# A change to a kernel

A Trainium2 kernel in raw Bass. Each change is traced through the code before it is run; then its result is given, and at the end why.

## The inputs

From the reference program:

~~~python
kernel_name = 'mk_perceiver_d1_seqx_r4_20a85d'
~~~

The reference program's inputs, by name, type and shape:

~~~text
x: float32 [8, 64, 256]
ctx_768: float32 [8, 1601, 192]
mask_BxS2_bk0: bool [8, 1601]
L0_xattn_ln_x_g: float32 [192]
L0_xattn_ln_x_b: float32 [192]
L0_xattn_ln_l_g: float32 [256]
L0_xattn_ln_l_b: float32 [256]
L0_xattn_qn_g: float32 [64]
L0_xattn_kn_g: float32 [64]
L0_xattn_Wq: float32 [256, 256]
L0_xattn_Wkv: float32 [512, 192]
L0_xattn_Wlkv: float32 [512, 256]
L0_xattn_Wo: float32 [256, 256]
L0_xattn_bo: float32 [256]
L0_attn_mu0: float32 [256]
L0_attn_W_x0: float32 [160, 256]
L0_attn_W_x2: float32 [256, 160]
L0_attn_x_bias: float32 [5, 256]
L0_attn_W_r: float32 [128, 256]
L0_attn_W_w1: float32 [64, 256]
L0_attn_W_w2: float32 [128, 64]
L0_attn_b_w2: float32 [128]
L0_attn_W_k: float32 [128, 256]
L0_attn_W_v: float32 [256, 256]
L0_attn_W_g: float32 [256, 256]
L0_attn_bonus: float32 [4, 32]
L0_attn_gn_weight: float32 [256]
L0_attn_gn_bias: float32 [256]
L0_attn_W_o: float32 [256, 256]
L0_ffn_gate_w: float32 [16, 256]
L0_ffn_e_bias: float32 [16]
L0_ffn_gate_proj: float32 [16, 128, 256]
L0_ffn_up_proj: float32 [16, 128, 256]
L0_ffn_down_proj: float32 [16, 256, 128]
L0_ffn_shared_gate_w: float32 [128, 256]
L0_ffn_shared_up_w: float32 [128, 256]
L0_ffn_shared_down_w: float32 [256, 128]
~~~

## The kernel

This version passes the check below. Parts that the changes do not touch are left out, as marked.

~~~python
from contextlib import ExitStack
import numpy as np
import concourse.bass as bass
from concourse import mybir
F32 = mybir.dt.float32
F32R = mybir.dt.float32r
BF16 = mybir.dt.bfloat16
U8 = mybir.dt.uint8
I32 = mybir.dt.int32
ALU = mybir.AluOpType
ACT = mybir.ActivationFunctionType
AX = mybir.AxisListType
P = 128
B, T, D = 8, 64, 256
S, DC = 1601, 192
H, DH = 4, 64
NT = B * T // P
HALF = DC // 2
W = HALF + 1
ROW = DC + 1
# ... lines 21 to 25 left out
NPAIR = H // 2
ROWS = W + 1
NE, INTER, TOPK, TOPG, NGRP = 16, 128, 4, 2, 4
LEVELS = 6
# ... lines 30 to 33 left out
def constants():
# ... lines 35 to 37 left out
    sums = np.zeros((P, LEVELS, P), np.float32)
    pick = np.zeros((P, LEVELS, P // 2), np.int32)
    for lv in range(LEVELS):
# ... lines 41 to 54 left out
def build(nc, a, out):
    x_dram = a["x"].rearrange("b t d -> (b t) d").rearrange("(i p) d -> p i d", p=P)
    out_dram = out.rearrange("b t d -> (b t) d").rearrange("(i p) d -> p i d", p=P)
    with ExitStack() as ctx:
# ... lines 59 to 62 left out
        bank = ctx.enter_context(nc.psum_tensor("bank", [P, 8, 512], F32))
        ps = [bank[:, i, :] for i in range(8)]
# ... lines 65 to 79 left out
        ident = sb("ident", [P, P])
        sums = sb("sums", [P, LEVELS, P])
        pick = sb("pick", [P, LEVELS, P // 2], I32)
# ... lines 83 to 91 left out
        before = sb("before", [P, NE * NE])
# ... lines 93 to 104 left out
        wo = sb("wo", [P, 2, D])
# ... lines 106 to 139 left out
        xn, wkv_raw, wq, wlkv, qk, _ = carve(at_temp, (P, NT, D), (HALF, 2, 2 * D), (P, 2, D), (P, 2, 2 * D), (P, 2, NT, D))
# ... lines 141 to 156 left out
        ysb, olat, yT, diag, mbc, row_max_part, _ = carve(0, (P, NPAIR, ROW), (P, NPAIR, P), (W, 2, NPAIR, P), (P, NPAIR, P), (P, D), (P, D), of=side)
        wt, xpb, fe, _ = carve(0, (65, B * T), (32, B * T), (P, 12, NT, NE), of=side)
# ... lines 159 to 163 left out
        aT, _ = carve(at_mixed, (P, NT, H, P))
        sil0, sil1, inter0, inter1, at_pw = carve(at_mixed, *[(P, B * T)] * 4)
        sil, inter = [sil0, sil1], [inter0, inter1]
        pw, _ = carve(at_pw, (P, 2, NT * NE * NE))
        pw = [pw[:, k].rearrange("p (i a b) -> p i a b", i=NT, a=NE) for k in range(2)]
        *tmix, at = carve(at_tmix, *[(P, B * T)] * 2)
        on, _ = carve(at_tmix - 2 * 2 * B * T, (P, NT, D))
        rblk1, _ = carve(at_tmix, (P, NT, H, P // 2))
        xpa, rT, rkT, ew, vn, sgT, ex, ruk, rblk0, at = carve(
            at, (P, B * T), (P, B * T), (P, B * T), (P, NT, 128), (P, NT, D), (P, 2, B * T), (P, LEVELS, B * T), (P, B * T), (P, NT, H, P // 2))
        rblk = [rblk0, rblk1]
        acc = ex[:, 0:2, :].rearrange("p a (i d) -> p (a i) d", d=D)
# ... lines 176 to 182 left out
        ctx_in = [[sem(f"ctx_in{i}_{k}") for k in range(2)] for i in range(4)]; ctxT_in = [sem(f"ctxT_in{i}") for i in range(2)]; sd_in = [sem(f"sd_in{i}") for i in range(2)]
# ... lines 184 to 203 left out
        res_mm = sem("res_mm"); res_add = sem("res_add")
        d_ready = sem("d_ready"); xx_ready = sem("xx_ready"); xp_mm = sem("xp_mm"); xp_act = sem("xp_act")
        wx2_zero = sem("wx2_zero"); wx2_in = sem("wx2_in"); mu_mm = sem("mu_mm"); mu_use = sem("mu_use"); mixed_even = sem("mixed_even"); mixed_odd = sem("mixed_odd")
        r_mm = sem("r_mm"); r_evac = sem("r_evac"); kk_mm = sem("kk_mm"); kk_evac = sem("kk_evac")
        w1_mm = sem("w1_mm"); w1_act = sem("w1_act"); w2_mm = sem("w2_mm"); w2_act = sem("w2_act")
        v_mm = sem("v_mm"); v_evac = sem("v_evac"); g_mm = sem("g_mm"); g_act = sem("g_act")
        e_mm = sem("e_mm"); e_act = sem("e_act"); ruk_ready = sem("ruk_ready"); dc_mm = sem("dc_mm")
        wv_centred = sem("wv_centred"); r_block = sem("r_block"); dc_evac = sem("dc_evac"); vd_ready = sem("vd_ready"); a_zero = sem("a_zero"); left_ready = sem("left_ready"); right_ready = sem("right_ready"); r_zero = sem("r_zero"); a_mm = sem("a_mm"); a_pick = sem("a_pick")
# ... lines 212 to 247 left out
        def _(sp):
# ... lines 249 to 265 left out
            for dst, src in ((ident[:], a["c_ident"]), (cols[:], a["v_cols"]), (lnx[:], a["v_lnx"])):
# ... lines 267 to 279 left out
            for b in range(B):
# ... lines 281 to 294 left out
                if b == 0:
                    for dst, src in (
                        (wo[:], a["t_Wo"].rearrange("(c p) n -> p c n", p=P)),
# ... lines 298 to 333 left out
        def _(pool):
# ... lines 335 to 353 left out
            def context_scales(b, part):
# ... lines 355 to 360 left out
                then(pool.tensor_scalar(cguard[:, k, of], cve[:, k, of], 1e-16, None, ALU.mult))
                if b and part == 0:
                    pool.wait_ge(sdT_mm, b)
                pool.tensor_tensor(csd[:, of], cve[:, k, of], crs[:, k, of], ALU.mult).then_inc(ctx_ready, 1)
            def mask_bias():
                pool.wait_ge(mask_in_sem, 16)
                pool.tensor_scalar(mask_flat[:], mask_in[:], 1.0, -MASKED, ALU.subtract, ALU.mult).then_inc(mask_ready, 1)
            def latent_rms(half):
                pool.wait_ge(lat_ss, 4 * (half + 1))
                of_half = lambda v: v[:].rearrange("p (j x) -> p j x", j=2)[:, :, 2 * H * half:2 * H * (half + 1)]
                then(pool.tensor_scalar(of_half(qkr), of_half(qkss), 1.0 / DH, 1e-16, ALU.mult, ALU.max))
                pool.tensor_tensor(of_half(qkr), of_half(qkr), neg_half[:, 0:4 * H].rearrange("p (j x) -> p j x", j=2), ALU.pow).then_inc(lat_r, 1)
            def split_rest(n):
                b, g = divmod(n, NG)
                pool.wait_ge(xs_split, n + 1)
                k = 256 if g < NG - 1 else TAIL
                pool.tensor_tensor(xs_low[n % 3][:, :, 0:k], ctxT[b % 2][:, :, 256 * g:256 * g + k], xs_high[n % 3][:, :, 0:k].bitcast(F32), ALU.subtract).then_inc(xs_rest, 1)
            def key_scales(n):
                pool.wait_ge(k_ss, n + 1)
                r, k = shape(n)
                pool.tensor_tensor(kr[0:r, n % 2, 0:k], kg_[0:r, n % 2, 0:k], neg_half[0:r, 0:4 * k].rearrange("p (t h) -> p t h", h=H), ALU.pow).then_inc(k_r, 1)
            mask_bias()
            rstd(0)
            rstd(1)
            then(pool.memset(wx2a[:], 0.0))
            context_scales(0, 0)
            context_scales(0, 1)
            latent_rms(0)
            latent_rms(1)
            split_rest(0)
            split_rest(1)
            for u in range(groups):
                b, g = divmod(u, NG)
                if u + 2 < groups:
                    split_rest(u + 2)
                if g == 2 and b + 1 < B:
                    context_scales(b + 1, 1)
                key_scales(u)
                if g == 0 and b + 1 < B:
                    context_scales(b + 1, 0)
                if u == 0:
                    pool.wait_ge(fold_mm, 4)
                    pool.wait_ge(vlat_mm, 2)
                    pool.wait_ge(lat_nT, 4)
                    for i in (2, 3):
                        last = pool.memset(xh[i][:, :, DC:DC + 1], 1.0)
                    last.then_inc(wx2_zero, 1)
                if u == 6 * NG + 1:
                    rstd(2)
            rstd(3)
            pool.wait_ge(o_evac, 2 * B)
            pool.wait_ge(ln_rstd, 4)
            then(pool.memset(wt[64:65, :], 1.0))
            pool.memset(rblk[0], 0.0).then_inc(r_zero, 1)
            pool.wait_ge(r_zero, 1)
            for k, i in enumerate(ORDER):
                pool.wait_ge(mu_use, 2 * k + 2)
                pool.tensor_tensor(mixed[i][:, 1, :], tmix[1][:], xT[:, 1, :], ALU.add).then_inc(mixed_odd, 1)
                pool.wait_ge(mixed_odd, k + 1)
                if k == 3:
                    pool.wait_ge(r_mm, 1)
                    pool.wait_ge(w1_mm, 1)
                    pool.memset(aT.rearrange("p i h t -> p (i h t)"), 0.0).then_inc(a_zero, 1)
# ... lines 424 to 429 stand in the diff
            pool.tensor_tensor(vd.rearrange("p i (h d) -> p (i h) d", h=H), vn.rearrange("p i (h d) -> p (i h) d", h=H),
                               dcoef[:].rearrange("p i h -> p (i h)").unsqueeze(2).broadcast_to([P, NT * H, DH]), ALU.mult).then_inc(vd_ready, 1)
            def gate_up_low(e):
                pool.wait_ge(gu_high, e + 1)
                pool.tensor_tensor(gu_part[e % 2][1].rearrange("p a b -> p (a b)"), experts[:, e, 0:512], gu_part[e % 2][0].rearrange("p a b -> p (a b)").bitcast(F32), ALU.subtract).then_inc(gu_low, 1)
# ... lines 435 to 450 stand in the diff
                if e + 1 < NE + 1:
                    down_low(e + 1)
        @block.tensor
# ... lines 454 to 459 stand in the diff
            def weight_sums():
                pe.wait_ge(pool_const, 1)
                pe.wait_ge(wkv_scaled, 1)
                for c in range(2):
                    mm(ps[4][0:HALF, :], ones[0:HALF, 0:HALF], wkv[0:HALF, c, :], c == 0, c == 1)
                for c in range(2):
                    last = mm(ps[5][0:1, :], lnx_b[:, c:c + 1], wkv_raw[:, c, :], c == 0, c == 1)
                last.then_inc(wkv_sums, 1)
            def turn_latents():
                pe.wait_ge(ln_out, 2 * NT)
                for i in range(NT):
                    for c in range(2):
                        last = nc.tensor.transpose(ps[c][:, i * P:(i + 1) * P], big[:, i, c * P:(c + 1) * P], ident[:])
                last.then_inc(tok_T, 1)
            def latent_queries(i):
                pe.wait_ge(tok_T_evac, 2)
                pe.wait_ge(lat_in, LATENT)
                to = ps[LATENT_BANK[i]]
                for c in range(2):
                    mm(to[:, 0:D], xT[:, c, i * P:(i + 1) * P], wq[:, c, :], c == 0, c == 1)
                for c in range(2):
                    last = mm(to[:, D:2 * D], xT[:, c, i * P:(i + 1) * P], wlkv[:, c, 0:D], c == 0, c == 1)
                last.then_inc(lat_mm, 1)
            def latent_values(k):
                for i in (2 * k, 2 * k + 1):
                    for c in range(2):
                        last = mm(ps[k][:, (i % 2) * D:(i % 2 + 1) * D], xT[:, c, i * P:(i + 1) * P], wlkv[:, c, D:2 * D], c == 0, c == 1)
                last.then_inc(vlat_mm, 1)
            def turn_queries():
                pe.wait_ge(lat_n, 2)
                for j in range(2):
                    for pair in range(NPAIR):
                        for i in range(NT):
                            last = nc.tensor.transpose(ps[LATENT_BANK[2 * j + pair]][:, i * P:(i + 1) * P], qk[:, j, i, pair * P:(pair + 1) * P], ident[:])
                        last.then_inc(lat_nT, 1)
            def turn_key_weights():
                pe.wait_ge(wkv_ready, 3)
                for pair in range(NPAIR):
                    for c in range(2):
                        last = nc.tensor.transpose(ps[4][:, pair * 194 + c * HALF:pair * 194 + c * HALF + HEIGHT[c]],
                                                   wkv[0:HEIGHT[c], c, pair * P:(pair + 1) * P], ident[0:HEIGHT[c], 0:HEIGHT[c]])
                last.then_inc(wkT_mm, 1)
            def turn_sd(b):
                pe.wait_ge(ctx_ready, 2 * (b + 1))
                if b == 1:
                    pe.wait_ge(ls_evac, 1)
                elif b:
                    pe.wait_ge(mbc_evac, b - 1)
                to = misc if b else ps[5]
                nc.tensor.transpose(to[0:FULL + 1, 0:P], csd[:], ident[:]).then_inc(sdT_mm, 1)
            def fold_queries():
                pe.wait_ge(wkT_evac, 1)
                pe.wait_ge(lat_nT_evac, 1)
                pe.wait_ge(sdT_evac, 1)
                for pair in range(NPAIR):
                    for c in range(2):
                        mm(ps[FOLD_BANK[2 * pair + c]][0:HEIGHT[c], :], wkT[:, pair, c * HALF:c * HALF + HEIGHT[c]], qb[:, pair:pair + 4 * NPAIR:NPAIR, :]).then_inc(fold_mm, 1)
            def refold_queries(b):
# ... lines 518 to 521 left out
                for c in range(2):
                    for pair in range(NPAIR):
                        last = mm(misc[0:HEIGHT[c], (2 * c + pair) * P:(2 * c + pair + 1) * P], wkT[:, pair, c * HALF:c * HALF + HEIGHT[c]], qb[:, b * NPAIR + pair, :])
                last.then_inc(refold_mm, 1)
            def keys(n):
# ... lines 527 to 540 left out
                for i, t in enumerate(tiles(g)):
                    for s, (x_, w_) in enumerate(((xs_high, 0), (xs_low, 0), (xs_high, 1))):
                        for c in range(2):
                            d = DEPTH[c]
                            last = mm(bank[0:rows(t), key_banks(n) + i, :], x_[n % 3][0:d, c, i * P:i * P + rows(t)],
                                      keyq[0:d, c, w_, 0:slot + 1:slot, :], s == 0 and c == 0, s == 2 and c == 1)
                last.then_inc(k_mm, 1)
            def latent_scores(b):
                if b == 0:
                    pe.wait_ge(lat_kT_evac, 1)
                for pair in range(NPAIR):
                    last = mm(spare_bank(b)[lat_rows(b), pair * P:(pair + 1) * P], klT[:, pair, b * T:(b + 1) * T], qb[:, b * NPAIR + pair, :])
                last.then_inc(ls_mm, 1)
            def turn_max(b):
# ... lines 555 to 563 left out
                for pair in range(NPAIR):
                    last = nc.tensor.transpose(misc[:, pair * P:(pair + 1) * P], row_max_part[:, pair * P:(pair + 1) * P], ident[:])
                last.then_inc(maxT_mm, 1)
            def spread_max(b):
                pe.wait_ge(max_diag, b + 1)
                mm(misc[:, 0:D], ones[:], diag[:].rearrange("p j k -> p (j k)")).then_inc(mbc_mm, 1)
            def context_sum(m):
# ... lines 571 to 574 left out
                for t in tiles(g):
                    r = rows(t)
                    for pair in range(NPAIR):
                        last = mm(y_bank[:, pair * D:pair * D + ROW], sn[b % 2][0:r, t, pair * P:(pair + 1) * P], xh[b % 4][0:r, t, :],
                           t == 0 and pair == 0, False, shared=True)
                last.then_inc(y_part, 1)
                if g == NG - 1:
                    for pair in range(NPAIR):
                        last = mm(y_bank[:, pair * D + ROW:pair * D + ROW + 1], lat_tile(b)[:, pair * P:(pair + 1) * P], ones[lat_rows(b), 0:1],
                                  False, pair == NPAIR - 1, shared=True)
                    last.then_inc(y_mm, 1)
            def latent_out(b):
# ... lines 587 to 592 left out
                for pair in range(NPAIR):
                    last = mm(misc[:, pair * P:(pair + 1) * P], lat_tile(b)[:, pair * P:(pair + 1) * P], vlat[lat_rows(b), b // 2, pair * P:(pair + 1) * P])
                last.then_inc(olat_mm, 1)
            def turn_sum(b):
# ... lines 597 to 600 left out
                for c in range(2):
                    for pair in range(NPAIR):
                        last = nc.tensor.transpose(misc[0:HEIGHT[c], (2 * c + pair) * P:(2 * c + pair + 1) * P], ysb[:, pair, c * HALF:c * HALF + HEIGHT[c]], ident[:])
                last.then_inc(yT_mm, 1)
            def head_out(b):
                pe.wait_ge(yT_evac, 2 * (b + 1))
                for pair in range(NPAIR):
                    to = misc[:, pair * P:(pair + 1) * P]
                    v = slice(D + pair * P, D + (pair + 1) * P)
                    mm(to, wkv[0:HALF, 0, v], yT[0:HALF, 0, pair, :], True, False)
                    mm(to, wkv[0:W, 1, v], yT[0:W, 1, pair, :], False, False)
                    last = mm(to, olat[:, pair, :], ident[:], False, True)
                last.then_inc(o_mm, 1)
            def project(i, to):
# ... lines 615 to 617 left out
                for c in range(NPAIR):
                    mm(to, oT[:, c, i * P:(i + 1) * P], wo[:, c, :], c == 0, False)
                last = mm(to, ones_row, bo[:], False, True)
                if i % 2:
                    last.then_inc(res_mm, 1)
            def turn_tokens(k, to):
                pe.wait_ge(ln_out, normed(2 + k))
                for i in (2 * (k % 2), 2 * (k % 2) + 1):
                    for c in range(2):
                        last = nc.tensor.transpose(to[:, c * 2 * P + (i % 2) * P:c * 2 * P + (i % 2 + 1) * P], big[:, i, c * P:(c + 1) * P], ident[:])
                last.then_inc(tok_T, 1)
            def first_rates(half):
                part = slice(half * 2 * P, (half + 1) * 2 * P)
                pe.wait_ge(xx_ready, 2 * (half + 1))
                for c in range(2):
                    mm(ps[2 * half][:, 0:2 * P], wx0[:, c, 0:P], mixed[0][:, c, part], c == 0, c == 1)
                for c in range(2):
                    last = mm(ps[2 * half + 1][0:32, 0:2 * P], wx0[:, c, P:160], mixed[0][:, c, part], c == 0, c == 1)
                last.then_inc(xp_mm, 1)
            weight_sums()
            turn_latents()
            for i in range(NT):
                latent_queries(i)
            turn_key_weights()
            latent_values(0)
            latent_values(1)
            turn_sd(0)
            turn_queries()
            fold_queries()
            for u in range(steps):
                b, g = divmod(u, NG)
                if u < groups:
                    keys(u)
                if g == 0 and b < B:
                    latent_scores(b)
                if g == 0 and 2 <= b <= 5:
                    refold_queries(b + 2)
                if g == 0 and b == 6:
                    project(0, misc[:, 0:D])
                    project(1, misc[:, D:2 * D])
                if g == 0 and b == B:
                    project(2, ps[5][:, 0:D])
                if g == 3 and b + 1 < B:
                    turn_sd(b + 1)
                if g == 5 and 2 <= b <= B + 1:
                    turn_sum(b - 2)
                if g == 6 and 2 <= b <= B + 1:
                    head_out(b - 2)
                if 0 <= u - SUM < groups:
                    context_sum(u - SUM)
                if g == 1 and 1 <= b <= B:
                    turn_max(b - 1)
                if g == 2 and 1 <= b <= B:
                    spread_max(b - 1)
                if g == 3 and 2 <= b <= B + 1:
                    latent_out(b - 2)
                if g == 4 and b == 7:
                    pe.wait_ge(olat_evac, 6)
# ... lines 676 to 682 stand in the diff
                i = ORDER[k]
                for c in range(2):
                    s = 2 * k + c
                    if s >= 4:
                        pe.wait_ge(mu_use, s - 3)
                    if i < 4:
                        mm(ps[s % 4][:], wx2a[:, i, c * P:(c + 1) * P], xpa[:]).then_inc(mu_mm, 1)
                    else:
                        mm(ps[s % 4][:], wx2b[:, c * P:(c + 1) * P], xpb[:]).then_inc(mu_mm, 1)
            def wait_mixed(k):
                pe.wait_ge(mixed_even, k + 1)
                pe.wait_ge(mixed_odd, k + 1)
            pe.wait_ge(wx2_in, 4 * 16)
            rates(0)
            rates(1)
            wait_mixed(0)
            for c in range(2):
                last = mm(ps[5][0:64, :], ww1[:, c, :], mixed[1][:, c, :], c == 0, c == 1)
            last.then_inc(w1_mm, 1)
            rates(2)
            wait_mixed(1)
            for c in range(2):
                last = mm(ps[4][:], wr[:, c, :], mixed[0][:, c, :], c == 0, c == 1)
            last.then_inc(r_mm, 1)
            rates(3)
            pe.wait_ge(w1_act, 1)
            for i in range(NT):
                last = mm(ps[7][:, i * P:(i + 1) * P], wt[:, i * P:(i + 1) * P], ww2[:])
            last.then_inc(w2_mm, 1)
            wait_mixed(2)
            for c in range(2):
                last = mm(ps[6][:], wk[:, c, :], mixed[2][:, c, :], c == 0, c == 1)
            last.then_inc(kk_mm, 1)
            rates(4)
            pe.wait_ge(w2_act, 1)
            pe.wait_ge(r_evac, 1)
            pe.wait_ge(kk_evac, 1)
            for half in range(2):
                first, last_lv = (1, 3) if half == 0 else (3, 6)
                for i in range(NT):
                    s = NT * half + i
                    if s >= 4:
                        pe.wait_ge(e_act, s - 3)
                    mm(ps[4 + s % 4][:, 0:(last_lv - first) * P], ew[:, i, :], sums[:, first:last_lv, :].rearrange("p l n -> p (l n)")).then_inc(e_mm, 1)
            pe.wait_ge(mu_use, 10)
            pe.wait_ge(ruk_ready, 1)
            for i in range(NT):
                last = mm(ps[3][:, 4 * i:4 * i + 4], ruk[:, i * P:(i + 1) * P], headsel[:])
            last.then_inc(dc_mm, 1)
            def values(k):
                wait_mixed(3)
                pe.wait_ge(wv_centred, 1)
                for i in (2 * k, 2 * k + 1):
                    for c in range(2):
                        last = mm(ps[k][:, (i % 2) * D:(i % 2 + 1) * D], mixed[3][:, c, i * P:(i + 1) * P], wv[:, c, :], c == 0, c == 1)
                last.then_inc(v_mm, 1)
            def gates(k):
                wait_mixed(4)
                if k == 1:
                    pe.wait_ge(dc_evac, 1)
                for c in range(2):
                    last = mm(ps[2 + k][:], wg[:, c, k * P:(k + 1) * P], mixed[4][:, c, :], c == 0, c == 1)
                last.then_inc(g_mm, 1)
            def weights(lv):
                if lv == 0:
                    pe.wait_ge(e_act, 2 * NT)
                if lv >= 2:
                    pe.wait_ge(a_pick, lv - 1)
                if lv:
                    pe.wait_ge(left_ready, lv)
                    pe.wait_ge(right_ready, lv)
                else:
                    pe.wait_ge(r_block, 1)
                for i in range(NT):
                    last = mm(ps[4 + 2 * (lv % 2) + i // 2][:, (i % 2) * 2 * P:(i % 2 + 1) * 2 * P], (ex[:, lv, :] if lv else rkT)[:, i * P:(i + 1) * P],
                              rblk[lv % 2][:, i].rearrange("p h q -> p (h q)"))
                last.then_inc(a_mm, 1)
            def own_values(half):
                pe.wait_ge(vd_ready, 1)
                pe.wait_ge(a_pick, LEVELS - 1)
                for i in (2 * half, 2 * half + 1):
                    mm(ps[4 + half][:, (i % 2) * D:(i % 2 + 1) * D], ident[:], vd[:, i, :], i % 2 == 0, False, shared=True)
            def weigh(half):
                pe.wait_ge(a_pick, LEVELS)
                for i in (2 * half, 2 * half + 1):
                    for h in range(H):
                        last = mm(ps[4 + half][:, (i % 2) * D + h * DH:(i % 2) * D + (h + 1) * DH], aT[:, i, h, :], vn[:, i, h * DH:(h + 1) * DH],
                                  False, i % 2 == 1 and h == H - 1, shared=True)
                last.then_inc(av_mm, 1)
            def turn_gated(half):
                pe.wait_ge(o_gated, half + 1)
                for i in (2 * half, 2 * half + 1):
                    for c in range(2):
                        last = nc.tensor.transpose(ps[6 + half][:, c * 2 * P + (i % 2) * P:c * 2 * P + (i % 2 + 1) * P], on[:, i, c * P:(c + 1) * P], ident[:])
                last.then_inc(oT2_mm, 1)
            def project_mixer(half):
                pe.wait_ge(oT2_ready, half + 1)
                pe.wait_ge(g_act, 2)
                for i in (2 * half, 2 * half + 1):
                    for c in range(2):
                        last = mm(ps[2 + half][:, (i % 2) * D:(i % 2 + 1) * D], oT2[:, c, i * P:(i + 1) * P], wo2[:, c, :], c == 0, c == 1)
                last.then_inc(res_mm, 1)
            values(0)
            for lv in range(LEVELS):
                weights(lv)
                if lv == 0:
                    values(1)
                if lv in (1, 2):
                    gates(lv - 1)
            own_values(0)
# ... lines 793 to 802 stand in the diff
                pe.wait_ge(tok_T_evac, 5 + half)
                for i in (2 * half, 2 * half + 1):
                    for c in range(2):
                        last = mm(ps[6][:, i * NE:(i + 1) * NE], xT[:, c, i * P:(i + 1) * P], gatew[:, c, :], c == 0, c == 1)
# ... lines 807 to 812 stand in the diff
            pe.wait_ge(res_add, 4)
            PASSES = ((0, 0), (1, 0), (0, 1))
            def down(e):
                pe.wait_ge(inter_low, e + 1)
                pe.wait_ge(ed_low, e + 1)
                for i in range(NT):
                    if e >= 2 and i % 2 == 0:
                        pe.wait_ge(acc_done, (e - 2) * NT + i + 2)
                    for s, (x_, w_) in enumerate(PASSES):
                        last = mm(ps[4 + 2 * (e % 2) + i // 2][:, (i % 2) * D:(i % 2 + 1) * D], inter_part[x_][:, i * P:(i + 1) * P], down_part[e % 2][w_], s == 0, s == 2)
                    if i % 2:
                        last.then_inc(down_mm, 1)
            for e in range(NE + 1):
                if e >= 2:
                    pe.wait_ge(inter_ready, e - 1)
                pe.wait_ge(gu_low, e + 1)
                for j in range(2):
                    for s, (x_, w_) in enumerate(PASSES):
                        for c in range(2):
                            last = mm(ps[2 * (e % 2) + j][:], gu_part[e % 2][w_][:, j, c * INTER:(c + 1) * INTER], x_part[x_][:, c, :], s == 0 and c == 0, s == 2 and c == 1)
                    last.then_inc(gu_mm, 1)
                if e >= 1:
                    down(e - 1)
            down(NE)
        @block.scalar
        def _(act):
            A = nc.scalar.activation
            def evac_latents():
                act.wait_ge(setup_in, SETUP)
                act.wait_ge(tok_T, 1)
                for c in range(2):
                    A(xT[:, c, :], ps[c][:], ACT.Identity, bias=lnl_b[:, c:c + 1], scale=lnl_g[:, c:c + 1]).then_inc(tok_T_evac, 1)
            def square_latents(i):
                act.wait_ge(lat_mm, i + 1)
                A(kn_sq(i), ps[(2, 3, 6, 7)[i]][:], ACT.Square).then_inc(lat_sq, 1)
            def evac_values(k):
                act.wait_ge(vlat_mm, k + 1)
                A(vlat[:, 2 * k:2 * k + 2, :].rearrange("p i d -> p (i d)"), ps[k][:], ACT.Copy).then_inc(vlat_evac, 1)
            def evac_queries():
                act.wait_ge(qkg_ready, 1)
                for pair in range(NPAIR):
                    act.wait_ge(lat_nT, pair + 1)
                    for h in range(2):
                        part = slice(h * DH, (h + 1) * DH)
                        last = A(qb[part, pair::NPAIR, h * T:(h + 1) * T], ps[2 + pair][part, :].rearrange("p (b t) -> p b t", b=B), ACT.Copy,
                                 scale=qkg[part, 0:1])
                last.then_inc(lat_nT_evac, 1)
            HEIGHT = (HALF, W)
            def fold_high_part(j):
                pair, c = divmod(j, 2)
                act.wait_ge(fold_mm, j + 1)
                A(keyq[0:HEIGHT[c], c, 0, 1:5, pair * P:(pair + 1) * P], ps[FOLD_BANK[j]][0:HEIGHT[c], :].rearrange("p (b q) -> p b q", b=4), ACT.Copy).then_inc(fold_high, 1)
            def refold_high_part(b):
                act.wait_ge(refold_mm, b - 3)
                for c in range(2):
                    last = A(keyq[0:HEIGHT[c], c, 0, b % 4 + 1, :], misc[0:HEIGHT[c], 2 * c * P:2 * (c + 1) * P], ACT.Copy)
                last.then_inc(refold_high, 1)
            def evac_sd(b):
# ... lines 871 to 988 left out
            A(rkT[:], ps[6][:], ACT.Copy).then_inc(kk_evac, 1)
            for s in range(2 * NT):
# ... lines 991 to 994 left out
                A(ex[:, first:last_lv, i * P:(i + 1) * P], ps[4 + s % 4][:, 0:n * P].rearrange("p (l n) -> p l n", l=n), ACT.Exp, scale=-1.0).then_inc(e_act, 1)
# ... lines 996 to 1045 left out
        def _(dve):
# ... lines 1047 to 1060 left out
            def norm_apply(n, src, dst):
                dve.wait_ge(ln_rstd, n + 1)
                for i in range(*NORMS[n]):
                    V.tensor_scalar(dst[:, i, :], src[:, i, :], mv[:, i, 0:1], rs[:, i:i + 1], ALU.subtract, ALU.mult).then_inc(ln_out, 1)
# ... lines 1065 to 1088 left out
            def scale_latents(half):
                dve.wait_ge(lat_r, half + 1)
                for i in (2 * half, 2 * half + 1):
                    for j in range(2):
                        last = V.tensor_tensor(qk[:, j, i, :].rearrange("p (h d) -> p h d", h=H),
                                               ps[(2, 3, 6, 7)[i]][:, j * D:(j + 1) * D].rearrange("p (h d) -> p h d", h=H),
                                               qkr[:, (j * NT + i) * H:(j * NT + i + 1) * H].unsqueeze(2).broadcast_to([P, H, DH]), ALU.mult)
# ... lines 1096 to 1114 left out
            def key_sums(n):
# ... lines 1116 to 1123 left out
                V.scalar_tensor_tensor(kg_[0:r, n % 2, 0:k], kss[0:r, n % 2, 0:k], 1.0 / DH,
                                       cguard[0:r, b % 2, 2 * g:2 * g + k].unsqueeze(2).broadcast_to([r, k, H]), ALU.mult, ALU.max).then_inc(k_ss, 1)
            def norm_scores(n):
# ... lines 1127 to 1131 left out
                V.tensor_tensor(sn[b % 2][0:r, 2 * g:2 * g + k, :].rearrange("p t (h q) -> p t h q", h=H),
                                bank[0:r, key_banks(n):key_banks(n) + k, D:2 * D].rearrange("p t (h q) -> p t h q", h=H),
                                kr[0:r, n % 2, 0:k].unsqueeze(3).broadcast_to([r, k, H, T]), ALU.mult).then_inc(s_norm, 1)
# ... lines 1135 to 1154 left out
            def max_diagonal(b):
                dve.wait_ge(maxT_mm, b + 1)
                then(V.tensor_reduce(qmax[:], misc[:, 0:D].rearrange("p (j k) -> p j k", j=NPAIR), AX.X, ALU.max))
                V.tensor_tensor(diag[:], ident[:].unsqueeze(1).broadcast_to([P, NPAIR, P]), qmax[:].unsqueeze(2).broadcast_to([P, NPAIR, P]), ALU.mult).then_inc(max_diag, 1)
# ... lines 1159 to 1168 left out
            def evac_sum(b):
# ... lines 1170 to 1175 left out
                V.tensor_tensor(ysb[:], y[:, :, 0:ROW], rl[:].unsqueeze(2).broadcast_to([P, NPAIR, ROW]), ALU.mult).then_inc(y_evac, 1)
            def evac_latent_out(b):
# ... lines 1178 to 1180 left out
                V.tensor_tensor(olat[:], misc[:, 0:2 * P].rearrange("p (j d) -> p j d", j=NPAIR), rl[:].unsqueeze(2).broadcast_to([P, NPAIR, P]), ALU.mult).then_inc(olat_evac, 1)
# ... lines 1182 to 1187 left out
            def differences(half):
                dve.wait_ge(tok_T_evac, 3 + half)
                part = slice(half * 2 * P, (half + 1) * 2 * P)
                for c in range(2):
# ... lines 1192 to 1194 left out
                    V.tensor_scalar(dv[:, :, 0:1], xv[:, :, 0:1], -1.0, None, ALU.mult).then_inc(d_ready, 1)
                for c in range(2):
                    dve.wait_ge(d_ready, 2 * half + c + 1)
                    V.scalar_tensor_tensor(mixed[0][:, c, part], delta[:, c, part], mu0[:, c:c + 1], xT[:, c, part], ALU.mult, ALU.add).then_inc(xx_ready, 1)
# ... lines 1199 to 1206 left out
            for c in range(2):
                last = V.tensor_scalar(wkv[0:HALF, c, :], wkv_raw[:, c, :], lnx_g[:, c:c + 1], None, ALU.mult)
            last.then_inc(wkv_scaled, 1)
            V.scalar_tensor_tensor(qkg[:], qg[:], DH ** -0.5, kg[:], ALU.mult, ALU.mult).then_inc(qkg_ready, 1)
# ... lines 1211 to 1217 left out
            for c in range(2):
                last = V.scalar_tensor_tensor(wkv[0:HALF, c, :], ps[4][0:HALF, :], -1.0 / DC, wkv[0:HALF, c, :], ALU.mult, ALU.add)
# ... lines 1220 to 1226 left out
                last = V.tensor_tensor(keyq[0:HEIGHT[c], c, 1, 0, :], wkv[0:HEIGHT[c], c, 0:D], keyq[0:HEIGHT[c], c, 0, 0, :].bitcast(F32), ALU.subtract)
            last.then_inc(wk_split, 1)
            for n in range(2, NG):
                group_stats(n)
            for i in range(NT):
                latent_sums(i)
            scale_latents(0)
            scale_latents(1)
            evac_latent_keys()
            for j in range(4):
                fold_low_part(j)
            for n in range(NG, LEAD):
                group_stats(n)
            for u in range(steps):
                b, g = divmod(u, NG)
                if u == 6 * NG + 1:
                    residual_stats(0, misc)
                if u == 7 * NG + 2:
                    dve.wait_ge(ls_mm, B)
                    norm_apply(2, X, big)
                if g != 2 and 0 <= u - SHIFT < groups:
                    shift_scores(u - SHIFT)
                if u < groups:
                    key_sums(u)
                if g == 2 and 2 <= b <= B + 1:
                    evac_sum(b - 2)
                if g == 3 and 2 <= b <= B + 1:
                    evac_latent_out(b - 2)
                if g == 1 and 1 <= b <= B:
                    max_diagonal(b - 1)
                if g == 2 and 0 <= u - SHIFT < groups:
                    shift_scores(u - SHIFT)
                if u + LEAD < groups:
                    group_stats(u + LEAD)
                if u < groups:
                    norm_scores(u)
                    running_max(u)
                if g == 0 and 2 <= b <= 5:
                    refold_low_part(b + 2)
            differences(0)
            residual_stats(1, ps[5])
            norm_apply(3, X, big)
            differences(1)
            dve.wait_ge(mixer_in, MIXER)
            by_head = lambda v: v[:].rearrange("p c (h d) -> p (c h) d", h=H)
            then(V.tensor_reduce(wv_mean[:, 0, :], by_head(wv), AX.X, ALU.add))
            then(V.tensor_scalar(wv_mean[:, 1, :], wv_mean[:, 0, :], 1.0 / DH, None, ALU.mult))
            V.tensor_tensor(by_head(wv), by_head(wv), wv_mean[:, 1, :].unsqueeze(2).broadcast_to([P, 2 * H, DH]), ALU.subtract).then_inc(wv_centred, 1)
            for k, i in enumerate(ORDER):
                for c in range(2):
                    s = 2 * k + c
                    dve.wait_ge(mu_mm, s + 1)
                    if c == 1 and k:
                        dve.wait_ge(mixed_odd, k)
                    V.scalar_tensor_tensor(tmix[c][:], ps[s % 4][:], xbias[:, c, i:i + 1], delta[:, c, :], ALU.add, ALU.mult).then_inc(mu_use, 1)
                    if c == 1:
                        dve.wait_ge(mu_use, s)
                        V.tensor_tensor(mixed[i][:, 0, :], tmix[0][:], xT[:, 0, :], ALU.add).then_inc(mixed_even, 1)
                        dve.wait_ge(mixed_even, k + 1)
# ... lines 1286 to 1296 stand in the diff
                if lv == 1:
                    dve.wait_ge(r_zero, 2)
                if lv >= 2:
                    dve.wait_ge(a_mm, lv - 1)
                for h in range(H):
                    part = slice(32 * h, 32 * h + 32)
                    right = lambda v: v.rearrange("p (n s m) -> p n s m", s=2, m=1 << lv)[:, :, 1]
                    last = V.tensor_tensor(rblk[lv % 2][part, :, h, :].rearrange("p i (n m) -> p i n m", m=1 << lv),
                                           right(ex[part, lv, :]).rearrange("p (i n) m -> p i n m", i=NT),
                                           right(rT[part]).rearrange("p (i n) m -> p i n m", i=NT), ALU.mult)
                last.then_inc(right_ready, 1)
            def heads(t_, half):
                return t_[:, 2 * half:2 * half + 2, :].rearrange("p i (h d) -> p (i h) d", h=H)
            def pick_weights(lv):
                dve.wait_ge(a_mm, lv + 1)
                if lv:
                    dve.wait_ge(a_pick, lv)
                for k in range(2):
                    last = V.copy_predicated(aT[:, 2 * k:2 * k + 2].rearrange("p i h (n s m) -> p (i h) n s m", s=2, m=1 << lv)[:, :, :, 1, :],
                                             pick[:, lv, :].rearrange("p (n m) -> p n m", m=1 << lv).unsqueeze(1).broadcast_to([P, 2 * H, P // 2 >> lv, 1 << lv]),
                                             ps[4 + 2 * (lv % 2) + k][:].rearrange("p (x n m) -> p x n m", x=2 * H, m=1 << lv))
                last.then_inc(a_pick, 1)
            def variance(half):
                dve.wait_ge(o_sq, half + 1)
                V.tensor_reduce(hs[:, 1, 2 * H * half:2 * H * (half + 1)], heads(big, half), AX.X, ALU.add).then_inc(gn_var, 1)
            def normalise(half):
                part = slice(2 * H * half, 2 * H * (half + 1))
                dve.wait_ge(gn_r, half + 1)
                V.tensor_tensor(heads(on, half), ps[4 + half][:].rearrange("p (x d) -> p x d", d=DH),
                                hs[:, 2, part].unsqueeze(2).broadcast_to([P, 2 * H, DH]), ALU.mult).then_inc(o_gated, 1)
            def gate(half):
                dve.wait_ge(oT2_evac, 2 * (half + 1))
                dve.wait_ge(g_act, 2)
                part = slice(half * 2 * P, (half + 1) * 2 * P)
                V.tensor_tensor(oT2[:, :, part], oT2[:, :, part], sgT[:, :, part], ALU.mult).then_inc(oT2_ready, 1)
            def residual_mixer(half):
                tl = slice(2 * half, 2 * half + 2)
                dve.wait_ge(res_mm, 3 + half)
# ... lines 1335 to 1348 stand in the diff
            normalise(0)
            normalise(1)
            gate(0)
            gate(1)
            residual_mixer(0)
            residual_mixer(1)
            for half in range(2):
                dve.wait_ge(x_high, half + 1)
                part = slice(half * 2 * P, (half + 1) * 2 * P)
                V.tensor_tensor(x_part[1][:, :, part], xT[:, :, part], x_part[0][:, :, part].bitcast(F32), ALU.subtract).then_inc(x_low, 1)
            def gated(e):
                dve.wait_ge(silu, e + 1)
                dve.wait_ge(gu_mm, 2 * e + 2)
                V.tensor_tensor(inter[e % 2][:], sil[e % 2][:], ps[2 * (e % 2) + 1][:], ALU.mult).then_inc(inter_ready, 1)
            def gated_low(e):
                dve.wait_ge(inter_high, e + 1)
                V.tensor_tensor(inter_part[1], inter[e % 2][:], inter_part[0].bitcast(F32), ALU.subtract).then_inc(inter_low, 1)
            def accumulate(e, tls):
                for i in tls:
                    dve.wait_ge(down_mm, 2 * e + i // 2 + 1)
                    if e >= 1:
                        dve.wait_ge(acc_done, NT * (e - 1) + i + 1)
                    y = ps[4 + 2 * (e % 2) + i // 2][:, (i % 2) * D:(i % 2 + 1) * D]
                    if e >= 1:
                        V.scalar_tensor_tensor(acc[:, i, :], y, fe[:, 7, i, e - 1:e], acc[:, i, :], ALU.mult, ALU.add).then_inc(acc_done, 1)
                    else:
                        V.tensor_tensor(acc[:, i, :], acc[:, i, :], y, ALU.add).then_inc(acc_done, 1)
            F = lambda k: fe[:, k]
            flat = lambda k: fe[:, k].rearrange("p i e -> p (i e)")
            dve.wait_ge(gate_exp, 1)
            then(V.tensor_scalar(flat(1), flat(0), 1.0, None, ALU.add))
            then(V.reciprocal(flat(2), flat(1)))
            then(V.tensor_tensor(F(3), F(2), ebias[:].unsqueeze(1).broadcast_to([P, NT, NE]), ALU.add))
            q4 = flat(3).rearrange("p (g e) -> p g e", e=4)
            G = lambda k: fg[:, k].rearrange("p i g -> p (i g)").unsqueeze(2)
            V.tensor_tensor(G(0), q4[:, :, 0:1], q4[:, :, 1:2], ALU.max)
            V.tensor_tensor(G(1), q4[:, :, 0:1], q4[:, :, 1:2], ALU.min)
            V.tensor_tensor(G(2), q4[:, :, 2:3], q4[:, :, 3:4], ALU.max)
            then(V.tensor_tensor(G(3), q4[:, :, 2:3], q4[:, :, 3:4], ALU.min))
            V.tensor_tensor(G(4), G(0), G(2), ALU.max)
            V.tensor_tensor(G(5), G(0), G(2), ALU.min)
            then(V.tensor_tensor(G(6), G(1), G(3), ALU.max))
            then(V.tensor_tensor(G(5), G(5), G(6), ALU.max))
            then(V.tensor_tensor(G(7), G(4), G(5), ALU.add))
            def ranks(src, n, table, w_, dst, between=(lambda: None, lambda: None)):
                other = src.unsqueeze(2).broadcast_to([P, NT, n, n])
                own = src.unsqueeze(3).broadcast_to([P, NT, n, n])
                V.tensor_tensor(w_[0], other, own, ALU.is_gt)
                then(V.tensor_tensor(w_[1], other, own, ALU.is_equal))
                between[0]()
                m_ = lambda k: w_[k].rearrange("p i a b -> p i (a b)")
                then(V.tensor_tensor(m_(1), m_(1), table.unsqueeze(1).broadcast_to([P, NT, n * n]), ALU.mult))
                then(V.tensor_tensor(m_(1), m_(1), m_(0), ALU.add))
                between[1]()
                then(V.tensor_reduce(dst, w_[1].rearrange("p i a b -> p (i a) b"), AX.X, ALU.add))
            gwv = [gw[:, k].rearrange("p i (a b) -> p i a b", a=4) for k in range(2)]
            ranks(fg[:, 7], NGRP, gbefore[:], gwv, fg[:, 0].rearrange("p i g -> p (i g)"))
            then(V.tensor_scalar(fg[:, 1].rearrange("p i g -> p (i g)"), fg[:, 0].rearrange("p i g -> p (i g)"), float(TOPG), None, ALU.is_lt))
            then(V.tensor_tensor(flat(4).rearrange("p (g e) -> p g e", e=4), q4, G(1).broadcast_to([P, NT * NGRP, 4]), ALU.mult))
# ... lines 1408 to 1417 left out
            then(V.scalar_tensor_tensor(flat(6), flat(5), float(TOPK), flat(2), ALU.is_lt, ALU.mult))
# ... lines 1419 to 1421 left out
            then(V.tensor_scalar(hs[:, 0, 12:12 + NT], hs[:, 0, 8:8 + NT], 2.5, None, ALU.mult))
            then(V.tensor_tensor(F(7), F(6), hs[:, 0, 12:12 + NT].unsqueeze(2).broadcast_to([P, NT, NE]), ALU.mult))
# ... lines 1424 to 1464 left out
~~~

## The check

Each version is built for the chip and then run in the instruction-level simulator with its race detector on. The run must end, and the outputs must be finite and agree with the reference within bounds. A version can fail by a data race, a semaphore race, a deadlock, NaN or inf, wrong values, a read of memory that it has not written, or a refusal by the build. The simulator fills memory that was never written with NaN and refuses most reads of bytes that still belong to an earlier tile.

## Change 1, to the kernel above

~~~diff
--- before.py
+++ after.py
@@ -424,6 +424,13 @@
             pool.wait_ge(mixed_even, 5)
             pool.memset(rblk[1], 0.0).then_inc(r_zero, 1)
             pool.wait_ge(r_zero, 2)
+            pool.wait_ge(kk_evac, 1)
+            for lv in range(1, LEVELS):
+                if lv in (1, 3):
+                    pool.wait_ge(e_act, NT * (lv // 3 + 1))
+                left = lambda v: v.rearrange("p (n s m) -> p n s m", s=2, m=1 << lv)[:, :, 0]
+                pool.tensor_tensor(left(ex[:, lv, :]), left(ex[:, lv, :]), left(rkT), ALU.mult).then_inc(left_ready, 1)
+                pool.wait_ge(left_ready, lv)
             pool.wait_ge(dc_evac, 1)
             pool.wait_ge(v_evac, 2)
             pool.wait_ge(tok_T, 3)
@@ -435,16 +442,16 @@
             def down_low(e):
                 pool.wait_ge(ed_high, e + 1)
                 pool.tensor_tensor(down_part[e % 2][1], ed[:, e, :], down_part[e % 2][0].bitcast(F32), ALU.subtract).then_inc(ed_low, 1)
+            gate_up_low(0)
+            gate_up_low(1)
+            down_low(0)
             for h in range(2):
                 pool.wait_ge(gn_var, h + 1)
                 part = slice(2 * H * h, 2 * H * (h + 1))
                 then(pool.tensor_scalar(hs[:, 2, part], hs[:, 1, part], 1.0 / DH, LN_EPS, ALU.mult, ALU.add))
                 pool.tensor_tensor(hs[:, 2, part], hs[:, 2, part], neg_half[:, 0:2 * H], ALU.pow).then_inc(gn_r, 1)
-            gate_up_low(0)
             rstd(4)
-            gate_up_low(1)
             rstd(5)
-            down_low(0)
             for e in range(NE + 1):
                 if e + 2 < NE + 1:
                     gate_up_low(e + 2)
@@ -454,6 +461,9 @@
         def _(pe):
             def mm(out_, l, r, start=True, stop=True, shared=False):
                 return nc.tensor.matmul(out_, l, r, start=start, stop=stop, skip_group_check=shared)
+            def keep_warm(to, n):
+                for _ in range(n):
+                    mm(to[:, 0:2 * P], ident[:], wo[:, 0, :])
             LATENT_BANK = (2, 3, 6, 7)
             HEIGHT = (HALF, W)
             DEPTH = (HALF, ROWS)
@@ -676,7 +686,9 @@
                     turn_tokens(0, misc)
             project(3, ps[5][:, D:2 * D])
             first_rates(0)
+            keep_warm(ps[6], 4)
             turn_tokens(1, ps[4])
+            keep_warm(ps[6], 3)
             first_rates(1)
             pe.wait_ge(xp_act, 4)
             def rates(k):
@@ -793,10 +805,12 @@
             own_values(1)
             weigh(0)
             weigh(1)
+            keep_warm(ps[0], 5)
             turn_gated(0)
             turn_gated(1)
             project_mixer(0)
             project_mixer(1)
+            keep_warm(ps[0], 5)
             pe.wait_ge(v_evac, 2)
             turn_tokens(2, ps[0])
             def router(half):
@@ -807,6 +821,7 @@
                 last.then_inc(gate_mm, 1)
             pe.wait_ge(oT2_evac, 4)
             router(0)
+            keep_warm(ps[4], 2)
             turn_tokens(3, ps[1])
             router(1)
             pe.wait_ge(x_low, 2)
@@ -1286,11 +1301,6 @@
             dve.wait_ge(r_evac, 1)
             dve.wait_ge(kk_evac, 1)
             V.scalar_tensor_tensor(ruk[:], rT[:], bonus[:, 0:1], rkT[:], ALU.mult, ALU.mult).then_inc(ruk_ready, 1)
-            def left_side(lv):
-                if lv == 3:
-                    dve.wait_ge(e_act, 2 * NT)
-                left = lambda v: v.rearrange("p (n s m) -> p n s m", s=2, m=1 << lv)[:, :, 0]
-                V.tensor_tensor(left(ex[:, lv, :]), left(ex[:, lv, :]), left(rkT), ALU.mult).then_inc(left_ready, 1)
             def right_side(lv):
                 if lv in (1, 3):
                     dve.wait_ge(e_act, NT * (lv // 3 + 1))
@@ -1335,14 +1345,11 @@
                 V.tensor_tensor(acc[:, tl, :], X[:, tl, :], ps[2 + half][:].rearrange("p (i d) -> p i d", i=2), ALU.add).then_inc(res_add, 1)
                 dve.wait_ge(res_add, 3 + half)
                 norm_tokens(4 + half, acc, big)
-            dve.wait_ge(e_act, NT)
-            left_side(1)
             right_side(1)
             dve.wait_ge(a_zero, 1)
             for lv in range(LEVELS):
                 pick_weights(lv)
                 if lv + 2 < LEVELS:
-                    left_side(lv + 2)
                     right_side(lv + 2)
             variance(0)
             variance(1)
~~~

### Trace

1. Hunks in order.
 - Pool gains a loop lv=1..5 writing the left columns of `ex[:, lv, :]`, with waits on `kk_evac` and `e_act` and increments of `left_ready`.
 - Pool moves `gate_up_low(0)`, `gate_up_low(1)` and `down_low(0)` ahead of the `gn_var` loop. This touches `gu_part`, `down_part`, `gu_low` and `ed_low`.
 - PE gains `keep_warm`, a matmul of `ident` and `wo[:, 0, :]` into 256 columns of a bank.
 - PE calls it on `ps[6]` (4, then 3), `ps[0]` (5, then 5) and `ps[4]` (2).
 - DVE loses `left_side`, its calls and `dve.wait_ge(e_act, NT)`.

2. New Pool loop: legality. `left(ex[:, lv, :])` views 512 columns as n, s, m with m = 1<<lv. At lv=1 it is 128 x 2 elements, at lv=3 it is 32 x 8, at lv=5 it is 8 x 32. `left(rkT)` has the same shape. `ex` and `rkT` come from `carve`, whose other views are SBUF tiles, so no PSUM operand reaches GpSimd. Output and first input are the same pattern, and each Q7 core stays on its own partitions.

3. Do the bytes exist before the Pool reads them? `rkT` is written by `A(rkT[:], ps[6][:], ACT.Copy).then_inc(kk_evac, 1)`, and `pool.wait_ge(kk_evac, 1)` precedes the loop. For `ex`, the PE uses `(1, 3)` for the first four products and `(3, 6)` for the next four. ACT writes levels 1 and 2 in increments 1..4 and levels 3..5 in 5..8. Pool waits 4*(1//3+1)=4 at lv=1 and 4*(3//3+1)=8 at lv=3. Levels 2, 4 and 5 inherit those waits. Every read is covered.

4. Who else touches the left columns? DVE `right_side` reads `[:, :, 1]` of `ex` and of `rT`, the other half of each 2m block, so the Pool write and the DVE read share no element. PE `weights(lv)` reads the whole `ex[:, lv, :]` only after `pe.wait_ge(left_ready, lv)`. Pool is now the only printed incrementer and waits its own count each trip, so count lv means levels 1..lv are done. `acc` covers `ex[:, 0:2, :]`; `residual_mixer` writes it after `res_mm` 3, which lies behind all `weights` on the PE.

5. Waits removed from DVE. `dve.wait_ge(e_act, NT)` stood before `right_side(1)`, whose own `if lv in (1, 3)` waits 4 at lv=1. The wait of 8 in `left_side(3)` is repeated in `right_side(3)`. `right_side(2)` follows `right_side(1)` on DVE, and levels 4 and 5 follow 3. `rblk[lv % 2]` keeps its waits on `r_zero` and on `a_mm` at lv-1. No dependency left with the removed lines.

6. Can the loop form a cycle? It sits after `r_zero` 2, which needs `mixed_even` 5. DVE gives that after `rates(4)`, and the PE issues `rates(4)` before the products behind `e_act`. Those need `w2_act`, `r_evac`, `kk_evac` and earlier `e_act` counts; no printed wait among them names `left_ready` or `vd_ready`. `vd_ready` now comes later, but its first PE use is `own_values(0)`, after all six `weights`. `weights(5)` needs `a_pick` 4, `left_ready` 5 and `right_ready` 5, and DVE needs only `a_mm` and `a_zero`, the latter raised earlier on Pool. The chain runs forward.

7. Moved splits. `gate_up_low(0)` waits `gu_high` 1, `gate_up_low(1)` waits 2, `down_low(0)` waits `ed_high` 1. All now precede `gn_r`. Would ACT raise these only after something needing `gn_r`, such as the evacuation of `turn_gated`? If so, Pool and ACT would wait on each other. The ACT lines that raise `gu_high` and `ed_high` are left out, as are the carves of `gu_part` and `down_part`. The printed lines neither show that cycle nor rule it out. The order e=0, 1 then 2.. keeps the counts, and `for e in range(NE + 1)` still starts with `gate_up_low(2)`. The place stays open as the main risk.

8. `keep_warm` operands. `wo[:, 0, :]` is 128 x 256 and `ident` 128 x 128; the output is 256 fp32, 1 KiB, inside one bank. `wo` has its own `sb`, is loaded at b == 0, and `project(3, ...)` reads it before the first call. No later writer of `wo` is printed. Default `start` and `stop` open and close each group.

9. `ps[6]` after `first_rates(0)`. Is an earlier reader of bank 6 still running? `first_rates(0)` waits `xx_ready` 2, raised in `differences(0)`, after the whole DVE loop on a strict FIFO queue. ACT squares of keys are presumably behind `key_sums`, though its wait lines are left out, like those of `project`. In the passing code `wk` overwrites bank 6 later. Between the new calls and that write no printed line reads bank 6, and `turn_tokens(1, ps[4])` and `first_rates(1)` use banks 4, 2 and 3. Printed lines show no conflict.

10. `ps[0]` after `weigh(1)`. The explicit `pe.wait_ge(v_evac, 2)` now comes after two `keep_warm` calls, so is the evacuation of `values(0)` ordered? `own_values` waits `vd_ready` 1, and Pool raises that only after `pool.wait_ge(v_evac, 2)`. The PE has therefore passed `v_evac` 2 transitively. The second set of five precedes `turn_tokens(2, ps[0])` on the same queue, and the Trainium skill's PSUM page states that matmul writes land in issue order.

11. `ps[4]` after `router(0)`. It held the mixer sums of half 0. `normalise(0)` reads them, and `turn_gated` waited `o_gated` 1 and 2. The square behind `o_sq` precedes `gn_var`, `gn_r` and `normalise`. Both readers are done. The clear of `has_written` over the bank, as the skill's PSUM page describes it, harms nothing: `weigh` has closed, and `down(0)` opens bank 4 with `s == 0`. The router's sums are in bank 6, a different bank.

12. Weighing. The riskiest new access by printed lines is the early write to `ps[0]`, closed by `pool.wait_ge(v_evac, 2)` before `vd_ready`. The in-place `ex` write is closed by `left_ready` and the `e_act` counts. The remaining doubt is step 7, a possible deadlock or alias resting on unseen ACT lines. The printed lines show no fault, so the forecast is a pass.

Verdict before the run: it passes the check (chance of passing: 72 in 100).

### Result

The version passed the check. It also gave the right result on a Trainium2 chip.

## Why change 1 passed

A near version failed with a data race:

~~~text
PsumBankConflict: PSUM bank conflict (core 0): PE WRITE(bank) and the earlier DVE READ(bank) both use PSUM bank 3, partitions 0-31, and nothing orders them: the earlier instruction is DVE instruction #710 and engine PE is only synchronized with DVE instructions through #709.
Prior Instruction I-5142 : DVE TensorTensor wait:S[res_mm]>=4 out=[dt.float32@arena_set+24832:[[28928, 128], [1, 512]]] in=[dt.float32@X_set+512:[[1024, 128], [1, 512]], dt.float32@bank_set+1536:[[4096, 128], [1, 512]]] op=AluOpType.add  update:S[res_add]++1
[cut]
~~~

From that version to this one:

~~~diff
--- before.py
+++ after.py
@@ -822,5 +822,5 @@
             pe.wait_ge(oT2_evac, 4)
             router(0)
-            keep_warm(ps[3], 2)
+            keep_warm(ps[4], 2)
             turn_tokens(3, ps[1])
             router(1)
~~~

The near version broke at the bank chosen for the `keep_warm` call after `router(0)`. At that point the PE has waited for `tok_T_evac` 5, which belongs to the tokens of half 0. `residual_mixer(1)` on DVE may still be reading bank 3 through `ps[2 + half]`; the PE's `pe.wait_ge(res_add, 4)` comes only later.

The near version wrote `ps[3]` there. The message reports a PE write against a DVE read of bank 3, the `TensorTensor` waiting `res_mm`>=4 and updating `res_add`, with PE synchronised only through #709, one short of #710. The PE instruction is cut, but the `keep_warm(ps[3], 2)` call is the only differing line, and with it moved to bank 4 the check passes.

In this version the call is `keep_warm(ps[4], 2)`. DVE's last printed read of bank 4 before it is `normalise(0)`, which raises `o_gated`, and `turn_gated` has already passed `pe.wait_ge(o_gated, half + 1)`. The next printed owner, `down(0)`, restarts the bank with `s == 0`. The deciding rule, that a bank needs an ordering between its last reader on another engine and a PE write, comes from the message and the Trainium skill's PSUM page.

The trace in hindsight. The forecast was right. Step 11 decided it: the printed reader of bank 4, `normalise(0)`, raises `o_gated`, which the PE waits for. It did not contrast this with bank 3, whose reader `residual_mixer(1)` is still open there. Step 6 was loose in saying that DVE needs only `a_mm` and `a_zero`: `right_side` also waits on `e_act` and `r_zero`, which do not depend on the new loop. Step 7 left the early `gate_up_low` and `down_low` waits open on left-out ACT lines; the pass settles that no deadlock or race arose there in the simulator, and the chip run gave the right result. Step 9 rested on a guess about key squares, marked "presumably", and on unseen wait lines of `project`; step 11 took the square behind `o_sq` from left-out ACT lines. Step 12 named the `ps[0]` write as riskiest; its closing line, `pool.wait_ge(v_evac, 2)` before `vd_ready`, stands.

To carry over. When filler matmuls are added to a PE stream, find for each target bank its last reader on another engine and the PE wait already passed that covers that read; a wait for the earlier half does not cover the later half's bank.
